# A change to a kernel

A Trainium2 kernel in Tile for eight cores. Each change is traced through the code before it is run; then its result is given, and at the end why.

## The inputs

From the reference program:

~~~python
kernel_name = 'mk_hybrid_d1_jaxref_r4_8af4b9'
~~~

The reference program's inputs, by name, type and shape, before any split over the cores:

~~~text
L0_attn_a_x: bfloat16 [16, 512, 256]
L0_attn_a_w_qkv: bfloat16 [768, 256]
L0_attn_a_w_out: bfloat16 [256, 256]
L0_attn_a_b_out: bfloat16 [256]
L0_attn_b_Wk: bfloat16 [256, 256]
L0_attn_b_bk: bfloat16 [256]
L0_attn_b_gk: bfloat16 [256]
L0_attn_b_betak: bfloat16 [256]
L0_attn_b_Wq: bfloat16 [256, 256]
L0_attn_b_bq: bfloat16 [256]
L0_attn_b_gq: bfloat16 [256]
L0_attn_b_betaq: bfloat16 [256]
L0_attn_b_Wv: bfloat16 [256, 256]
L0_attn_b_bv: bfloat16 [256]
L0_attn_b_gv: bfloat16 [256]
L0_attn_b_betav: bfloat16 [256]
L0_ffn_router_w: bfloat16 [256, 8]
L0_ffn_w1: bfloat16 [256, 1024]
L0_ffn_b1: bfloat16 [1024]
L0_ffn_w2: bfloat16 [1024, 256]
L0_ffn_b2: bfloat16 [256]
~~~

## The kernel

This version passes the check below. Lines that stand in the diff are not repeated here, as marked.

~~~python
import concourse.bass as bass
# ... lines 2 to 7 stand in the diff
ALU = mybir.AluOpType
AX = mybir.AxisListType
P = 128
B = 2
# ... lines 12 to 307 stand in the diff
        every = const.tile([P, 8, B * T * D], BF, name="every")
        with tc.collective(replica_groups=[list(range(8))], shared_outs=[every[:]], sems=1) as cc:
            (recv,) = cc.sems
            cc.remote_dma_broadcast_einops(every[:], mine[:], remote_sem=recv, repeat="R p f -> S p R f")
            cc.wait_inc(recv, 16, acquire=[every[:]])
        ov = out[:, :, :].rearrange("(r b) (t p) c -> p r b t c", r=8, p=P)
        for r in range(8):
            for b in range(B):
                eng = nc.sync if (r + b) % 2 == 0 else nc.scalar
                eng.dma_start(out=ov[:, r, b], in_=every[:, r, b * T * D:(b + 1) * T * D].rearrange("p (t c) -> p t c", t=T))
~~~

## The check

Each version is built for the chip and then run in the instruction-level simulator with its race detector on. The run must end, and the outputs must be finite and agree with the reference within bounds. A version can fail by a data race, a semaphore race, a deadlock, NaN or inf, wrong values, a read of memory that it has not written, or a refusal by the build. The simulator fills memory that was never written with NaN and refuses most reads of bytes that still belong to an earlier tile. Tile gives a tile its slot at its first write; tiles of one tag take their slots in the order in which the code first writes them, while other ready work may be reordered; a deadlock over slots is found when the kernel is built. The race detector takes semaphore waits and drains, with what follows from them, as order. Queue order serves between TensorE's matmuls and transposes, except in the row-tile case below; on another engine it does not order a compute instruction's write after an earlier compute instruction's read, whatever the distance. It also counts as data races, when nothing orders them, two engines on one PSUM bank and 32-partition quadrant, reads included; two matmuls from different row tiles of one tiling mode into one bank and quadrant; and two Pool instructions in which different Q7 cores both read or both write the same 16 partitions, the cores being counted from each operand's start partition. A wait on an engine's compute instruction covers its earlier compute instructions. Most reads of SBUF or PSUM bytes last written under another tensor's name are refused, padding included.

## Change 1, to the kernel above

~~~diff
--- before.py
+++ after.py
@@ -2,6 +2,7 @@
 import concourse.tile as tile
 from concourse import mybir
 from concourse.masks import make_identity
+from contextlib import ExitStack
 BF = mybir.dt.bfloat16
 F32 = mybir.dt.float32
 ACT = mybir.ActivationFunctionType
@@ -12,296 +13,392 @@
 T = 4
 D = 256
 F = 1024
+EPS = 1e-5
 def input_shard_spec():
     return {"L0_attn_a_x": (("core_a", "core_b", "hbm"), None, None)}
 def kernel(tc, ins, outs):
     nc = tc.nc
     I = {k.removeprefix("L0_"): v for k, v in ins.items()}
     out = outs[0]
-    from contextlib import ExitStack
+    V, S, G, PE = nc.vector, nc.scalar, nc.gpsimd, nc.tensor
+    gates, members = {}, {}
+    SETS = {0: "natural_log_exp_and_others", 1: "gelu_apprx_tanh_and_others",
+            2: "natural_log_exp_and_others", 3: "gelu_apprx_tanh_and_others"}
+    order = mybir.DependencyInfo(mybir.DependencyClass.NoSync, mybir.DependencyReason.DATA)
+    def after(a, b):
+        tc.add_manual_dep(a.ins, b.ins.name, order, reason="activation table order")
+    def phased(phase, inst):
+        if phase not in gates:
+            raise AssertionError(phase)
+        after(inst, gates[phase])
+        members.setdefault(phase, []).append(inst)
+        return inst
+    def open_phase(phase):
+        g = S.preload_act_table_set(SETS[phase])
+        for m in members.get(phase - 1, []):
+            after(g, m)
+        if phase - 1 in gates:
+            after(g, gates[phase - 1])
+        gates[phase] = g
     with ExitStack() as es:
         const = es.enter_context(tc.tile_pool(name="const", bufs=1))
         work = es.enter_context(tc.tile_pool(name="work", bufs=2))
-        psum = es.enter_context(tc.tile_pool(name="psum", bufs=3, space=bass.MemoryType.PSUM))
+        psum = es.enter_context(tc.tile_pool(name="psum", bufs=6, space=bass.MemoryType.PSUM))
         psumt = es.enter_context(tc.tile_pool(name="psumt", bufs=2, space=bass.MemoryType.PSUM))
-        V, S, G, PE = nc.vector, nc.scalar, nc.gpsimd, nc.tensor
+        def bank(name):
+            return psum.tile([P, 512], F32, tag="mm", name=name)
+        def tbank(name):
+            return psumt.tile([P, 1024], BF, tag="tr", name=name)
+        open_phase(0)
         x_t = [const.tile([P, T, D], BF, name=f"x{b}") for b in range(B)]
-        for b in range(B):
-            nc.sync.dma_start(out=x_t[b][:], in_=I["attn_a_x"][b].rearrange("(t p) c -> p t c", p=P))
         wq_nat = const.tile([P, 6, D], BF, name="wq_nat")
+        wo_nat = const.tile([P, 2, D], BF, name="wo_nat")
+        w1 = const.tile([P, 2, F], BF, name="w1")
+        w2 = const.tile([P, 8, D], BF, name="w2")
+        rw = const.tile([P, 2, 8], BF, name="rw")
+        wr = const.tile([P, 2, 3, D], BF, name="wr")
+        nc.sync.dma_start(out=x_t[0][:], in_=I["attn_a_x"][0].rearrange("(t p) c -> p t c", p=P))
         nc.scalar.dma_start(out=wq_nat[:], in_=I["attn_a_w_qkv"][:, :].rearrange("(j p) c -> p j c", p=P))
-        wo_nat = const.tile([P, 2, D], BF, name="wo_nat")
+        nc.sync.dma_start(out=x_t[1][:], in_=I["attn_a_x"][1].rearrange("(t p) c -> p t c", p=P))
         nc.scalar.dma_start(out=wo_nat[:], in_=I["attn_a_w_out"][:, :].rearrange("(j p) c -> p j c", p=P))
-        w1 = const.tile([P, 2, F], BF, name="w1")
+        nc.sync.dma_start(out=rw[:], in_=I["ffn_router_w"][:, :].rearrange("(j p) e -> p j e", p=P))
         nc.sync.dma_start(out=w1[:], in_=I["ffn_w1"][:, :].rearrange("(j p) f -> p j f", p=P))
-        w2 = const.tile([P, 8, D], BF, name="w2")
         nc.sync.dma_start(out=w2[:], in_=I["ffn_w2"][:, :].rearrange("(j p) c -> p j c", p=P))
-        rw = const.tile([P, 2, 8], BF, name="rw")
-        nc.sync.dma_start(out=rw[:], in_=I["ffn_router_w"][:, :].rearrange("(j p) e -> p j e", p=P))
-        wkqv = const.tile([P, 2, 768], BF, name="wkqv")
         for i, n in enumerate(("Wk", "Wq", "Wv")):
-            nc.sync.dma_start(out=wkqv[:, :, i * D:(i + 1) * D],
-                              in_=I[f"attn_b_{n}"][:, :].rearrange("(j p) d -> p j d", p=P))
-        vec = const.tile([16, P], BF, name="vec")
-        nc.gpsimd.dma_start(out=vec[0:8, :], in_=I["ffn_b1"][:].rearrange("(r c) -> r c", c=P))
-        for i, n in enumerate(("gk", "gq", "betak", "betaq")):
-            nc.gpsimd.dma_start(out=vec[8 + 2 * i:10 + 2 * i, :], in_=I[f"attn_b_{n}"][:].rearrange("(r c) -> r c", c=P))
-        brow = const.tile([1, 1024], BF, name="brow")
-        for i, n in enumerate(("attn_b_bk", "attn_b_bq", "attn_b_bv", "ffn_b2")):
-            nc.gpsimd.dma_start(out=brow[:, i * D:(i + 1) * D], in_=I[n][:].rearrange("(o c) -> o c", o=1))
-        rows = const.tile([P, 3, D], BF, name="rows")
-        for i, n in enumerate(("attn_a_b_out", "attn_b_gv", "attn_b_betav")):
-            nc.gpsimd.dma_start(out=rows[:, i, :], in_=I[n][:].rearrange("(o c) -> o c", o=1).partition_broadcast(P)
-                                if False else I[n][:].partition_broadcast(P))
+            nc.sync.dma_start(out=wr[:, :, i, :], in_=I[f"attn_b_{n}"][:, :].rearrange("(j p) d -> p j d", p=P))
         ident = const.tile([P, P], BF, name="ident")
         make_identity(nc, ident[:])
-        mask = const.tile([P, 8, 17], F32, name="mask")
+        rows = const.tile([P, 4, D], BF, name="rows")
+        R_BO, R_GV, R_BV, R_B2 = range(4)
+        vec = const.tile([16, P], BF, name="vec")
+        b3 = const.tile([3, D], BF, name="b3")
+        G.dma_start(out=rows[:, R_BO, :], in_=I["attn_a_b_out"][:].partition_broadcast(P))
+        mask = const.tile([P, 8, 16], F32, name="mask")
         V.memset(mask[:], 1.0)
         G.affine_select(out=mask[:], in_=mask[:], compare_op=ALU.is_ge, fill=0.0, base=0,
-                        pattern=[[-16, 8], [0, 17]], channel_multiplier=1)
+                        pattern=[[-16, 8], [0, 16]], channel_multiplier=1)
         G.affine_select(out=mask[:], in_=mask[:], compare_op=ALU.is_ge, fill=0.0, base=15,
-                        pattern=[[16, 8], [0, 17]], channel_multiplier=-1)
+                        pattern=[[16, 8], [0, 16]], channel_multiplier=-1)
+        def late_vectors():
+            G.dma_start(out=vec[0:8, :], in_=I["ffn_b1"][:].rearrange("(r c) -> r c", c=P))
+            G.dma_start(out=rows[:, R_B2, :], in_=I["ffn_b2"][:].partition_broadcast(P))
+            for i, n in enumerate(("gk", "gq", "betak")):
+                G.dma_start(out=vec[8 + 2 * i:10 + 2 * i, :],
+                            in_=I[f"attn_b_{n}"][:].rearrange("(r c) -> r c", c=P))
+            for i, n in enumerate(("bv", "bk", "bq")):
+                G.dma_start(out=b3[i:i + 1, :], in_=I[f"attn_b_{n}"][:].rearrange("(o c) -> o c", o=1))
+            G.dma_start(out=rows[:, R_GV, :], in_=I["attn_b_gv"][:].partition_broadcast(P))
+            G.dma_start(out=rows[:, R_BV, :], in_=I["attn_b_betav"][:].partition_broadcast(P))
         ones_row = const.tile([1, P], BF, name="ones_row")
         V.memset(ones_row[:], 1.0)
-        mhalf = const.tile([P, 16], F32, name="mhalf")
+        mhalf = const.tile([P, T], F32, name="mhalf")
         V.memset(mhalf[:], -0.5)
-        pv = psumt.tile([P, 1024], BF, tag="tr", name="pv")
-        PE.transpose(pv[:, 0:16], vec[:], ident[0:16, 0:16])
-        cvec = const.tile([P, 16], F32, name="cvec")
-        V.tensor_copy(cvec[:], pv[:, 0:16])
+        eps_c = const.tile([P, 1], F32, name="eps_c")
+        V.memset(eps_c[:], EPS)
+        avg = const.tile([P, P], BF, name="avg")
+        V.memset(avg[:], 1.0 / D)
+        va = [const.tile([P, T, 2, 129], BF, name=f"va{b}") for b in range(B)]
+        vb = [const.tile([P, T, 258], BF, name=f"vb{b}") for b in range(B)]
+        for b in range(B):
+            V.memset(va[b][:, :, :, 128:129], 1.0)
+            V.memset(vb[b][:, :, 256:258], 1.0)
         wqT = const.tile([P, 2, 768], BF, name="wqT")
         woT = const.tile([P, 2, D], BF, name="woT")
-        for j in range(2):
-            pt = psumt.tile([P, 1024], BF, tag="tr", name="pt")
-            for i in range(6):
-                PE.transpose(pt[:, i * P:(i + 1) * P], wq_nat[:, i, j * P:(j + 1) * P], ident[:])
-            S.copy(wqT[:, j, :], pt[:, 0:768])
-        pt = psumt.tile([P, 1024], BF, tag="tr", name="pt")
-        for j in range(2):
-            for i in range(2):
-                PE.transpose(pt[:, j * D + i * P:j * D + (i + 1) * P], wo_nat[:, i, j * P:(j + 1) * P], ident[:])
-        S.copy(woT[:].rearrange("p a b -> p (a b)"), pt[:, 0:512])
-        def rstd_of(mv, n, tag):
-            r = work.tile([P, n], F32, tag=f"rs{tag}", name=f"rs{tag}")
-            V.tensor_scalar(r[:], mv[:, :, 1], 1e-5, None, op0=ALU.add)
-            r2 = work.tile([P, n], F32, tag=f"rr{tag}", name=f"rr{tag}")
-            G.tensor_tensor(r2[:], r[:], mhalf[:, 0:n], op=ALU.pow)
-            return r2
-        def layernorm(x, tag):
-            mv = work.tile([P, T, 2], F32, tag="mv", name="mv")
-            for t in range(T):
-                st = work.tile([P, 6], F32, tag="st", name="st", bufs=6)
+        def prep_qkv():
+            for j in range(2):
+                pt = tbank("ptw")
+                for i in range(6):
+                    PE.transpose(pt[:, i * P:(i + 1) * P], wq_nat[:, i, j * P:(j + 1) * P], ident[:])
+                S.copy(wqT[:, j, :], pt[:, 0:768])
+        def prep_out():
+            pt = tbank("pto")
+            for j in range(2):
+                for i in range(2):
+                    PE.transpose(pt[:, j * D + i * P:j * D + (i + 1) * P], wo_nat[:, i, j * P:(j + 1) * P], ident[:])
+            S.copy(woT[:].rearrange("p a b -> p (a b)"), pt[:, 0:512])
+        cvec = const.tile([P, 20], F32, name="cvec")
+        gkq = const.tile([P, 2], F32, name="gkq")
+        bkq = const.tile([P, 2], F32, name="bkq")
+        wc = const.tile([P, 2, 3, D], BF, name="wc")
+        b3c = const.tile([3, D], BF, name="b3c")
+        def prep_b1():
+            pv = tbank("pv")
+            PE.transpose(pv[:, 0:16], vec[:], ident[0:16, 0:16])
+            V.tensor_copy(cvec[:, 0:14], pv[:, 0:14])
+        def prep_attn_b():
+            s = work.tile([P, 6], F32, tag="wsum", name="wsum")
+            wv6 = wr[:].rearrange("p j i d -> p (j i) d")
+            V.tensor_reduce(s[:], wv6, axis=AX.X, op=ALU.add)
+            m = work.tile([P, 6], F32, tag="wmean", name="wmean")
+            V.tensor_scalar(m[:], s[:], 1.0 / D, None, op0=ALU.mult)
+            wc6 = wc[:].rearrange("p j i d -> p (j i) d")
+            for k in range(6):
+                V.tensor_scalar(wc6[:, k, :], wv6[:, k, :], m[:, k:k + 1], None, op0=ALU.subtract)
+            sb = work.tile([3, 1], F32, tag="bsum", name="bsum")
+            V.tensor_reduce(sb[:], b3[:], axis=AX.X, op=ALU.add)
+            mb = work.tile([3, 1], F32, tag="bmean", name="bmean")
+            V.tensor_scalar(mb[:], sb[:], 1.0 / D, None, op0=ALU.mult)
+            V.tensor_scalar(b3c[:], b3[:], mb[:, 0:1], None, op0=ALU.subtract)
+            pv = tbank("pv3")
+            for j in range(2):
+                PE.transpose(pv[:, 4 * j:4 * j + 3], b3c[:, j * P:(j + 1) * P], ident[0:3, 0:3])
+            V.tensor_copy(cvec[:, 14:20].rearrange("p (j i) -> p j i", j=2),
+                          pv[:, 0:8].rearrange("p (j i) -> p j i", j=2)[:, :, 0:3])
+            V.tensor_tensor(gkq[:], cvec[:, 8:10], cvec[:, 10:12], op=ALU.mult)
+            V.tensor_tensor(bkq[:], cvec[:, 12:14], cvec[:, 10:12], op=ALU.mult)
+        def rstd_act(dst, src, n, phase, scale=1.0):
+            l = work.tile([P, n], F32, tag=f"ln{n}", name="lnv", bufs=3)
+            phased(phase, S.activation(l[:], src, ACT.Ln, bias=eps_c[:, 0:1], scale=scale))
+            phased(phase, S.activation(dst, l[:], ACT.Exp, scale=-0.5))
+        def layernorm(x, tag, phase=None):
+            mv = work.tile([P, T, 2], F32, tag="mv", name="mv", bufs=4)
+            for t in range(T):
+                st = work.tile([P, 6], F32, tag="st", name="st", bufs=8)
                 V.bn_stats(st[:], x[:, t, :])
                 V.bn_aggr(mv[:, t, :], st[:])
-            r = rstd_of(mv, T, "ln")
+            r = work.tile([P, T], F32, tag="rs", name="rs", bufs=4)
+            if phase is None:
+                ve = work.tile([P, T], F32, tag="ve", name="ve", bufs=4)
+                V.tensor_scalar(ve[:], mv[:, :, 1], EPS, None, op0=ALU.add)
+                G.tensor_tensor(r[:], ve[:], mhalf[:], op=ALU.pow)
+            else:
+                rstd_act(r[:], mv[:, :, 1], T, phase)
             xn = work.tile([P, T, D], BF, tag=f"xn{tag}", name="xn")
             for t in range(T):
                 V.tensor_scalar(xn[:, t, :], x[:, t, :], mv[:, t, 0:1], r[:, t:t + 1],
                                 op0=ALU.subtract, op1=ALU.mult)
             return xn
-        def transpose_tok(xn):
-            pt = psumt.tile([P, 2, T * P], BF, tag="tr", name="pt")
+        def transpose_tok(xn, eng):
+            pt = tbank("pt")
             for t in range(T):
                 for j in range(2):
-                    PE.transpose(pt[:, j, t * P:(t + 1) * P], xn[:, t, j * P:(j + 1) * P], ident[:])
-            xT = work.tile([P, 2, T * P], BF, tag="xT", name="xT", bufs=3)
-            V.tensor_copy(xT[:], pt[:])
+                    PE.transpose(pt[:, j * 512 + t * P:j * 512 + (t + 1) * P], xn[:, t, j * P:(j + 1) * P], ident[:])
+            xT = work.tile([P, 2, T * P], BF, tag="xT", name="xT", bufs=4)
+            flat = xT[:].rearrange("p j t -> p (j t)")
+            if eng is S:
+                S.copy(flat, pt[:])
+            else:
+                V.tensor_copy(flat, pt[:])
             return xT
-        vaug = [const.tile([P, T, 16, 17], BF, name=f"vaug{b}") for b in range(B)]
-        for b in range(B):
-            G.memset(vaug[b][:], 1.0)
-        vb = [const.tile([P, T, 258], BF, name=f"vb{b}") for b in range(B)]
-        for b in range(B):
-            G.memset(vb[b][:], 1.0)
         st_x = [x_t[b] for b in range(B)]
         def attn_a(b):
             x = st_x[b]
-            xn = layernorm(x, "a")
-            xT = transpose_tok(xn)
+            xn = layernorm(x, "a", 0)
+            xT = transpose_tok(xn, S)
             xb = work.tile([P, T, D], BF, tag="xb", name="xb")
-            G.tensor_tensor(xb[:], x[:], rows[:, 0:1, :].to_broadcast([P, T, D]), op=ALU.add)
-            pq = psum.tile([P, 2, 512], F32, tag="mm", name="pq")
+            G.tensor_tensor(xb[:], x[:], rows[:, R_BO:R_BO + 1, :].to_broadcast([P, T, D]), op=ALU.add)
+            k = work.tile([P, T, D], BF, tag="k", name="k")
+            for h in range(2):
+                pk, pv = bank("pk"), bank("pv")
+                for ps, lo in ((pk, 256), (pv, 512)):
+                    for u in range(2):
+                        t = 2 * h + u
+                        for j in range(2):
+                            PE.matmul(ps[:, u * D:(u + 1) * D], lhsT=xT[:, j, t * P:(t + 1) * P],
+                                      rhs=wqT[:, j, lo:lo + D], start=(j == 0), stop=(j == 1))
+                e = work.tile([P, 512], BF, tag="e", name="e", bufs=4)
+                phased(0, S.activation(e[:], pk[:], ACT.Exp))
+                e1 = work.tile([P, 512], BF, tag="e1", name="e1", bufs=4)
+                V.tensor_scalar(e1[:], e[:], 1.0, None, op0=ALU.min)
+                V.scalar_tensor_tensor(k[:, 2 * h:2 * h + 2, :].rearrange("p u c -> p (u c)"), in0=pk[:], scalar=1.0,
+                                       in1=e1[:], op0=ALU.add, op1=ALU.max)
+                S.copy(va[b][:, 2 * h:2 * h + 2, :, 0:128], pv[:].rearrange("p (u g c) -> p u g c", u=2, g=2))
+            qT = work.tile([P, 2, 512], BF, tag="qT", name="qT")
             for m in range(2):
+                pq = bank("pq")
                 for j in range(2):
-                    PE.matmul(pq[:, m, :], lhsT=wqT[:, j, m * P:(m + 1) * P], rhs=xT[:, j, :],
+                    PE.matmul(pq[:], lhsT=wqT[:, j, m * P:(m + 1) * P], rhs=xT[:, j, :],
                               start=(j == 0), stop=(j == 1))
-            e = work.tile([P, 2, 512], BF, tag="eq", name="eq")
-            S.activation(e[:], pq[:], ACT.Exp)
-            e1 = work.tile([P, 2, 512], BF, tag="e1", name="e1")
-            V.tensor_scalar(e1[:], e[:], 1.0, None, op0=ALU.min)
-            qT = work.tile([P, 2, 512], BF, tag="qT", name="qT")
-            V.scalar_tensor_tensor(qT[:], in0=pq[:], scalar=1.0, in1=e1[:], op0=ALU.add, op1=ALU.max)
-            k = work.tile([P, T, D], BF, tag="k", name="k")
-            for h in range(2):
-                pk = psum.tile([P, 2, 512], F32, tag="mm", name="pk")
-                for u in range(2):
-                    t = 2 * h + u
-                    for j in range(2):
-                        PE.matmul(pk[:, u, :], lhsT=xT[:, j, t * P:(t + 1) * P], rhs=wqT[:, j, 256:768],
-                                  start=(j == 0), stop=(j == 1))
-                ek = work.tile([P, 2, D], BF, tag="ek", name="ek")
-                S.activation(ek[:], pk[:, :, 0:D], ACT.Exp)
-                ek1 = work.tile([P, 2, D], BF, tag="ek1", name="ek1")
-                V.tensor_scalar(ek1[:], ek[:], 1.0, None, op0=ALU.min)
-                V.scalar_tensor_tensor(k[:, 2 * h:2 * h + 2, :], in0=pk[:, :, 0:D], scalar=1.0, in1=ek1[:],
-                                       op0=ALU.add, op1=ALU.max)
-                for u in range(2):
-                    S.copy(vaug[b][:, 2 * h + u, :, 0:16],
-                           pk[:, u, D:512].rearrange("p (h m) -> p h m", m=16))
-            pkv = psum.tile([P, 2, 512], F32, tag="mm", name="pkv")
+                e = work.tile([P, 512], BF, tag="e", name="e", bufs=4)
+                phased(0, S.activation(e[:], pq[:], ACT.Exp))
+                e1 = work.tile([P, 512], BF, tag="e1", name="e1", bufs=4)
+                V.tensor_scalar(e1[:], e[:], 1.0, None, op0=ALU.min)
+                V.scalar_tensor_tensor(qT[:, m, :], in0=pq[:], scalar=1.0, in1=e1[:], op0=ALU.add, op1=ALU.max)
+            pkv = bank("pkv")
             for g in range(2):
                 for t in range(T):
-                    PE.matmul(pkv[:, g, 0:136], lhsT=k[:, t, g * P:(g + 1) * P],
-                              rhs=vaug[b][:, t, 8 * g:8 * g + 8, :].rearrange("p h m -> p (h m)"),
+                    PE.matmul(pkv[:, g * 129:(g + 1) * 129], lhsT=k[:, t, g * P:(g + 1) * P], rhs=va[b][:, t, g, :],
                               start=(t == 0), stop=(t == T - 1))
-            kvbd = work.tile([P, 2, 136], BF, tag="kvbd", name="kvbd")
-            for g in range(2):
-                V.tensor_tensor(kvbd[:, g, :], pkv[:, g, 0:136], mask[:].rearrange("p h m -> p (h m)"), op=ALU.mult)
+            pkvv = pkv[:, 0:258].rearrange("p (g c) -> p g c", g=2)
+            kvbd = work.tile([P, 2, 128], BF, tag="kvbd", name="kvbd")
+            V.tensor_tensor(kvbd[:], pkvv[:, :, 0:128],
+                            mask[:].rearrange("p h m -> p (h m)").unsqueeze(1).to_broadcast([P, 2, 128]), op=ALU.mult)
+            ksbd = work.tile([P, 2, 8], BF, tag="ksbd", name="ksbd")
+            V.tensor_tensor(ksbd[:], pkvv[:, :, 128:129].to_broadcast([P, 2, 8]),
+                            mask[:, :, 0].unsqueeze(1).to_broadcast([P, 2, 8]), op=ALU.mult)
+            pd = bank("pd")
+            for t in range(T):
+                for g in range(2):
+                    PE.matmul(pd[:, t * 16 + g * 8:t * 16 + g * 8 + 8], lhsT=qT[:, g, t * P:(t + 1) * P],
+                              rhs=ksbd[:, g, :], start=True, stop=True)
+            den = work.tile([P, 64], F32, tag="den", name="den")
+            V.tensor_scalar(den[:], pd[:, 0:64], 1e-6, None, op0=ALU.add)
+            z = work.tile([P, 64], F32, tag="z", name="z")
+            V.reciprocal(z[:], den[:])
             at = work.tile([P, T, D], BF, tag="at", name="at")
             for h in range(2):
-                pn = psum.tile([P, 2, 512], F32, tag="mm", name="pn")
+                pn = bank("pn")
                 for u in range(2):
                     t = 2 * h + u
                     for g in range(2):
-                        PE.matmul(pn[:, u, g * 136:(g + 1) * 136], lhsT=qT[:, g, t * P:(t + 1) * P],
+                        PE.matmul(pn[:, u * D + g * P:u * D + (g + 1) * P], lhsT=qT[:, g, t * P:(t + 1) * P],
                                   rhs=kvbd[:, g, :], start=True, stop=True)
-                pnv = pn[:, :, 0:272].rearrange("p u (h m) -> p u h m", m=17)
-                den = work.tile([P, 2, 16], F32, tag="den", name="den")
-                V.tensor_scalar(den[:], pnv[:, :, :, 16], 1e-6, None, op0=ALU.add)
-                z = work.tile([P, 2, 16], F32, tag="z", name="z")
-                V.reciprocal(z[:], den[:])
-                V.tensor_tensor(at[:, 2 * h:2 * h + 2, :].rearrange("p u (h m) -> p u h m", m=16),
-                                pnv[:, :, :, 0:16], z[:].unsqueeze(3).to_broadcast([P, 2, 16, 16]), op=ALU.mult)
-            aT = transpose_tok(at)
+                V.tensor_tensor(at[:, 2 * h:2 * h + 2, :].rearrange("p u (h m) -> p (u h) m", m=16),
+                                pn[:].rearrange("p (a m) -> p a m", m=16),
+                                z[:, 32 * h:32 * h + 32].unsqueeze(2).to_broadcast([P, 32, 16]), op=ALU.mult)
+            aT = transpose_tok(at, S)
             x1 = work.tile([P, T, D], BF, tag="x1", name="x1")
-            po = psum.tile([P, T, D], F32, tag="mm", name="po")
+            for h in range(2):
+                po = bank("po")
+                for u in range(2):
+                    t = 2 * h + u
+                    for j in range(2):
+                        PE.matmul(po[:, u * D:(u + 1) * D], lhsT=aT[:, j, t * P:(t + 1) * P], rhs=woT[:, j, :],
+                                  start=(j == 0), stop=(j == 1))
+                V.tensor_tensor(x1[:, 2 * h:2 * h + 2, :].rearrange("p u c -> p (u c)"), po[:],
+                                xb[:, 2 * h:2 * h + 2, :].rearrange("p u c -> p (u c)"), op=ALU.add)
+            st_x[b] = x1
+        def ffn(b, tag, phase):
+            x = st_x[b]
+            xn = layernorm(x, "f", phase - 1 if b == 0 else None)
+            if phase not in gates:
+                open_phase(phase)
+            xT = transpose_tok(xn, V)
+            pr = bank("pr")
             for t in range(T):
                 for j in range(2):
-                    PE.matmul(po[:, t, :], lhsT=aT[:, j, t * P:(t + 1) * P], rhs=woT[:, j, :],
-                              start=(j == 0), stop=(j == 1))
-            V.tensor_tensor(x1[:], po[:], xb[:], op=ALU.add)
-            st_x[b] = x1
-        def ffn(b, tag):
-            x = st_x[b]
-            xn = layernorm(x, "f")
-            xT = transpose_tok(xn)
-            pr = psum.tile([P, T, 8], F32, tag="mm", name="pr")
-            for t in range(T):
-                for j in range(2):
-                    PE.matmul(pr[:, t, :], lhsT=xT[:, j, t * P:(t + 1) * P], rhs=rw[:, j, :],
+                    PE.matmul(pr[:, t * 8:(t + 1) * 8], lhsT=xT[:, j, t * P:(t + 1) * P], rhs=rw[:, j, :],
                               start=(j == 0), stop=(j == 1))
             top = work.tile([P, T, 8], F32, tag="top", name="top")
             for t in range(T):
-                V.max(top[:, t, :], pr[:, t, :])
+                V.max(top[:, t, :], pr[:, t * 8:(t + 1) * 8])
             dl = work.tile([P, 2, T], F32, tag="dl", name="dl")
-            V.tensor_tensor(dl[:, 0, :], top[:, :, 0], top[:, :, 1], op=ALU.subtract)
-            V.tensor_tensor(dl[:, 1, :], top[:, :, 1], top[:, :, 0], op=ALU.subtract)
+            G.tensor_tensor(dl[:, 0, :], top[:, :, 0], top[:, :, 1], op=ALU.subtract)
+            G.tensor_tensor(dl[:, 1, :], top[:, :, 1], top[:, :, 0], op=ALU.subtract)
             th = work.tile([P, 2, T], F32, tag="th", name="th")
-            S.activation(th[:], dl[:], ACT.Tanh, scale=0.5)
+            phased(phase, S.activation(th[:], dl[:], ACT.Tanh, scale=0.5))
             pw = work.tile([P, 2, T], F32, tag="pw", name="pw")
-            V.tensor_scalar(pw[:], th[:], 0.5, 0.5, op0=ALU.mult, op1=ALU.add)
+            G.tensor_scalar(pw[:], th[:], 0.5, 0.5, op0=ALU.mult, op1=ALU.add)
             sc = work.tile([P, T], F32, tag="sc", name="sc")
-            V.tensor_tensor(sc[:], pw[:, 0, :], pw[:, 1, :], op=ALU.add)
+            G.tensor_tensor(sc[:], pw[:, 0, :], pw[:, 1, :], op=ALU.add)
+            sb2 = work.tile([P, T, D], BF, tag="sb2", name="sb2")
+            G.tensor_tensor(sb2[:], rows[:, R_B2:R_B2 + 1, :].to_broadcast([P, T, D]),
+                            sc[:].unsqueeze(2).to_broadcast([P, T, D]), op=ALU.mult)
+            xs = work.tile([P, T, D], BF, tag="xs", name="xs")
+            G.tensor_tensor(xs[:], sb2[:], x[:], op=ALU.add)
             hT = work.tile([P, 8, 512], BF, tag="hT", name="hT")
-            for f2 in range(4):
-                ph = psum.tile([P, 2, 512], F32, tag="mm", name="ph")
-                for u in range(2):
-                    f = 2 * f2 + u
-                    for j in range(2):
-                        PE.matmul(ph[:, u, :], lhsT=w1[:, j, f * P:(f + 1) * P], rhs=xT[:, j, :],
-                                  start=(j == 0), stop=(j == 1))
-                    S.activation(hT[:, f, :], ph[:, u, :], ACT.Gelu_apprx_tanh, bias=cvec[:, f:f + 1])
+            for f in range(8):
+                ph = bank("ph")
+                for j in range(2):
+                    PE.matmul(ph[:], lhsT=w1[:, j, f * P:(f + 1) * P], rhs=xT[:, j, :],
+                              start=(j == 0), stop=(j == 1))
+                phased(phase, S.activation(hT[:, f, :], ph[:], ACT.Gelu_apprx_tanh, bias=cvec[:, f:f + 1]))
             x2 = work.tile([P, T, D], BF, tag="x2" + tag, name="x2")
             for h in range(2):
-                py = psum.tile([P, 2, 512], F32, tag="mm", name="py")
+                py = bank("py")
                 for u in range(2):
                     t = 2 * h + u
                     for f in range(8):
-                        PE.matmul(py[:, u, 0:D], lhsT=hT[:, f, t * P:(t + 1) * P], rhs=w2[:, f, :],
-                                  start=(f == 0), stop=False)
-                    PE.matmul(py[:, u, 0:D], lhsT=ones_row[:], rhs=brow[:, 768:1024], start=False, stop=True)
-                    V.scalar_tensor_tensor(x2[:, t, :], in0=py[:, u, 0:D], scalar=sc[:, t:t + 1], in1=x[:, t, :],
-                                           op0=ALU.mult, op1=ALU.add)
+                        PE.matmul(py[:, u * D:(u + 1) * D], lhsT=hT[:, f, t * P:(t + 1) * P], rhs=w2[:, f, :],
+                                  start=(f == 0), stop=(f == 7))
+                    V.scalar_tensor_tensor(x2[:, t, :], in0=py[:, u * D:(u + 1) * D], scalar=sc[:, t:t + 1],
+                                           in1=xs[:, t, :], op0=ALU.mult, op1=ALU.add)
             st_x[b] = x2
         def attn_b(b):
             x = st_x[b]
-            xn = layernorm(x, "b")
-            xT = transpose_tok(xn)
+            xn = layernorm(x, "b", None if b == 0 else 2)
+            xT = transpose_tok(xn, S)
+            p1 = work.tile([P, T, D], BF, tag="p1", name="p1")
+            G.tensor_tensor(p1[:], x[:], xn[:], op=ALU.add)
             pre = work.tile([P, T, D], BF, tag="pre", name="pre")
-            G.tensor_tensor(pre[:], x[:], xn[:], op=ALU.add)
-            y = work.tile([P, T, 768], BF, tag="y", name="y")
-            mv = work.tile([P, T, 3, 2], F32, tag="mvb", name="mvb")
-            for t in range(T):
-                py = psum.tile([P, 1024], F32, tag="mm", name="pyb")
-                for lo, hi in ((0, 512), (512, 768)):
-                    for j in range(2):
-                        PE.matmul(py[:, lo:hi], lhsT=xT[:, j, t * P:(t + 1) * P], rhs=wkqv[:, j, lo:hi],
-                                  start=(j == 0), stop=False)
-                    PE.matmul(py[:, lo:hi], lhsT=ones_row[:], rhs=brow[:, lo:hi], start=False, stop=True)
-                S.copy(y[:, t, :], py[:, 0:768])
-                for i in range(3):
-                    st = work.tile([P, 6], F32, tag="st", name="st", bufs=6)
-                    V.bn_stats(st[:], y[:, t, i * D:(i + 1) * D])
-                    V.bn_aggr(mv[:, t, i, :], st[:])
-            r = rstd_of(mv[:].rearrange("p t i s -> p (t i) s"), 12, "b")
-            yn = work.tile([P, T, 512], BF, tag="yn", name="yn")
-            v1 = work.tile([P, T, D], BF, tag="v1", name="v1")
-            for t in range(T):
-                for i in range(3):
-                    dst = yn[:, t, i * D:(i + 1) * D] if i < 2 else v1[:, t, :]
-                    V.tensor_scalar(dst, y[:, t, i * D:(i + 1) * D], mv[:, t, i, 0:1],
-                                    r[:, 3 * t + i:3 * t + i + 1], op0=ALU.subtract, op1=ALU.mult)
-            v2 = work.tile([P, T, D], BF, tag="v2", name="v2")
-            G.tensor_tensor(v2[:], v1[:], rows[:, 1:2, :].to_broadcast([P, T, D]), op=ALU.mult)
-            G.tensor_tensor(vb[b][:, :, 0:D], v2[:], rows[:, 2:3, :].to_broadcast([P, T, D]), op=ALU.add)
+            G.tensor_tensor(pre[:], p1[:], rows[:, R_BV:R_BV + 1, :].to_broadcast([P, T, D]), op=ALU.add)
             kq = work.tile([P, 2, 2, 512], BF, tag="kq", name="kq")
             for i in range(2):
-                pt = psumt.tile([P, 2, T * P], BF, tag="tr", name="pt")
-                for t in range(T):
+                pp = []
+                sq = work.tile([P, 2, 512], BF, tag="sq", name="sq")
+                for m in range(2):
+                    ps = bank("pkq")
                     for j in range(2):
-                        PE.transpose(pt[:, j, t * P:(t + 1) * P], yn[:, t, i * D + j * P:i * D + (j + 1) * P], ident[:])
-                for j in range(2):
-                    V.tensor_scalar(kq[:, i, j, :], pt[:, j, :], cvec[:, 8 + 2 * i + j:9 + 2 * i + j],
-                                    cvec[:, 12 + 2 * i + j:13 + 2 * i + j], op0=ALU.mult, op1=ALU.add)
+                        PE.matmul(ps[:], lhsT=wc[:, j, i, m * P:(m + 1) * P], rhs=xT[:, j, :],
+                                  start=(j == 0), stop=(j == 1))
+                    S.activation(sq[:, m, :], ps[:], ACT.Square, bias=cvec[:, 15 + 3 * m + i:16 + 3 * m + i])
+                    pp.append(ps)
+                pss = bank("pss")
+                for m in range(2):
+                    PE.matmul(pss[:], lhsT=avg[:], rhs=sq[:, m, :], start=(m == 0), stop=(m == 1))
+                rb = work.tile([P, 512], F32, tag="rb", name="rb")
+                rstd_act(rb[:], pss[:], 512, 2)
+                for m in range(2):
+                    bias = cvec[:, 15 + 3 * m + i:16 + 3 * m + i]
+                    if i == 1:
+                        V.scalar_tensor_tensor(kq[:, 1, m, :], in0=pp[m][:], scalar=bias, in1=rb[:],
+                                               op0=ALU.add, op1=ALU.mult)
+                    else:
+                        k1 = work.tile([P, 512], F32, tag="k1", name="k1")
+                        V.scalar_tensor_tensor(k1[:], in0=pp[m][:], scalar=bias, in1=rb[:],
+                                               op0=ALU.add, op1=ALU.mult)
+                        V.tensor_scalar(kq[:, 0, m, :], k1[:], gkq[:, m:m + 1], bkq[:, m:m + 1],
+                                        op0=ALU.mult, op1=ALU.add)
+            for h in range(2):
+                pv = bank("pvb")
+                ss = work.tile([P, 2], F32, tag="ss", name="ss")
+                for u in range(2):
+                    t = 2 * h + u
+                    for j in range(2):
+                        PE.matmul(pv[:, u * D:(u + 1) * D], lhsT=xT[:, j, t * P:(t + 1) * P], rhs=wc[:, j, 2, :],
+                                  start=(j == 0), stop=False)
+                    PE.matmul(pv[:, u * D:(u + 1) * D], lhsT=ones_row[:], rhs=b3c[0:1, :], start=False, stop=True)
+                for u in range(2):
+                    junk = work.tile([P, D], BF, tag="junk", name="junk")
+                    S.activation(junk[:], pv[:, u * D:(u + 1) * D], ACT.Square, accum_out=ss[:, u:u + 1])
+                rv = work.tile([P, 2], F32, tag="rv", name="rv")
+                rstd_act(rv[:], ss[:], 2, 2, scale=1.0 / D)
+                for u in range(2):
+                    V.scalar_tensor_tensor(vb[b][:, 2 * h + u, 0:D], in0=pv[:, u * D:(u + 1) * D], scalar=rv[:, u:u + 1],
+                                           in1=rows[:, R_GV, :], op0=ALU.mult, op1=ALU.mult)
             x3 = work.tile([P, T, D], BF, tag="x3", name="x3")
             nm = work.tile([P, T], F32, tag="nm", name="nm")
-            for h in range(2):
-                ps = psum.tile([P, 2, 512], F32, tag="mm", name="ps")
+            ri = work.tile([P, T], F32, tag="ri", name="ri")
+            for h in range(2):
                 pr = work.tile([P, 2, 512], BF, tag="pr", name="prb")
                 for u in range(2):
                     t = 2 * h + u
+                    ps = bank("psc")
                     for j in range(2):
-                        PE.matmul(ps[:, u, :], lhsT=kq[:, 0, j, t * P:(t + 1) * P], rhs=kq[:, 1, j, :],
+                        PE.matmul(ps[:], lhsT=kq[:, 0, j, t * P:(t + 1) * P], rhs=kq[:, 1, j, :],
                                   start=(j == 0), stop=(j == 1))
-                V.tensor_reduce(nm[:, 2 * h:2 * h + 2], ps[:], axis=AX.X, op=ALU.max, negate=True)
-                for u in range(2):
-                    S.activation(pr[:, u, :], ps[:, u, :], ACT.Exp, bias=nm[:, 2 * h + u:2 * h + u + 1])
-                pt = psumt.tile([P, 2, T, P], BF, tag="tr", name="ptp")
+                    V.tensor_reduce(nm[:, t:t + 1], ps[:], axis=AX.X, op=ALU.max, negate=True)
+                    phased(2, S.activation(pr[:, u, :], ps[:], ACT.Exp, bias=nm[:, t:t + 1]))
+                pt = tbank("ptp")
                 for u in range(2):
                     for L in range(T):
-                        PE.transpose(pt[:, u, L, :], pr[:, u, L * P:(L + 1) * P], ident[:])
+                        PE.transpose(pt[:, u * 512 + L * P:u * 512 + (L + 1) * P], pr[:, u, L * P:(L + 1) * P], ident[:])
                 pT = work.tile([P, 2, T, P], BF, tag="pT", name="pT")
-                V.tensor_copy(pT[:], pt[:])
-                pav = psum.tile([P, 2, 512], F32, tag="mm", name="pav")
-                for u in range(2):
+                V.tensor_copy(pT[:].rearrange("p u l t -> p (u l t)"), pt[:])
+                for u in range(2):
+                    t = 2 * h + u
+                    pav = bank("pav")
                     for L in range(T):
-                        PE.matmul(pav[:, u, 0:257], lhsT=pT[:, u, L, :], rhs=vb[b][:, L, 0:257],
+                        PE.matmul(pav[:, 0:257], lhsT=pT[:, u, L, :], rhs=vb[b][:, L, 0:257],
                                   start=(L == 0), stop=(L == T - 1))
-                ri = work.tile([P, 2], F32, tag="ri", name="ri")
-                V.reciprocal(ri[:], pav[:, :, 256])
-                for u in range(2):
-                    t = 2 * h + u
-                    V.scalar_tensor_tensor(x3[:, t, :], in0=pav[:, u, 0:D], scalar=ri[:, u:u + 1], in1=pre[:, t, :],
+                    V.reciprocal(ri[:, t:t + 1], pav[:, 256:257])
+                    V.scalar_tensor_tensor(x3[:, t, :], in0=pav[:, 0:D], scalar=ri[:, t:t + 1], in1=pre[:, t, :],
                                            op0=ALU.mult, op1=ALU.add)
             st_x[b] = x3
-        for b in range(B):
-            attn_a(b)
-        for b in range(B):
-            ffn(b, "m")
-        for b in range(B):
-            attn_b(b)
-        for b in range(B):
-            ffn(b, "o")
+        prep_qkv()
+        attn_a(0)
+        late_vectors()
+        prep_out()
+        attn_a(1)
+        prep_b1()
+        ffn(0, "m", 1)
+        prep_attn_b()
+        ffn(1, "m", 1)
+        open_phase(2)
+        attn_b(0)
+        attn_b(1)
+        ffn(0, "o", 3)
+        ffn(1, "o", 3)
         mine = const.tile([P, B * T * D], BF, name="mine")
         for b in range(B):
             G.tensor_copy(mine[:, b * T * D:(b + 1) * T * D], st_x[b][:].rearrange("p t c -> p (t c)"))
~~~

### Trace

**Step 1. The diff, hunk by hunk.**
- The imports gain ExitStack, and `EPS` is named.
- Phase helpers are added: `phased`, `open_phase`, `gates`, `members`, NoSync edges and `preload_act_table_set`.
- Pools: `psum` goes to 6 buffers through `bank` ([P,512] F32) and `psumt` stays at 2 through `tbank` ([P,1024] BF).
- Loads are reordered. `wkqv` becomes `wr`, `brow` becomes `b3` plus a fourth row of `rows`, and `vec` is filled in `late_vectors`.
- Constants: `mask` is 16 wide; `eps_c`, `avg`, `va` and `vb` are new or refilled.
- Weight prep: `prep_qkv`, `prep_out`, `prep_b1` and `prep_attn_b`, with `cvec` 20 wide.
- Bodies: `layernorm` has two forms. `attn_a` has a separate denominator, `ffn` folds b2, and `attn_b` normalises from centred weights.
- The call order at the end is changed.

**Step 2. PSUM space and slots.** A [P,512] F32 tile is 2048 bytes, one bank, and so is [P,1024] BF. Six and two make eight banks, the whole of PSUM. Can slots of "mm" deadlock? The widest holding is in `attn_b`: two `pkq` tiles live while `pss` is written, so three banks. The next trip takes three more, six in all, and the first trip's readers wait on nothing later. In `attn_a`, `pk` and `pv` take two per h. Every reader of a bank needs only tiles written earlier in code, so the slots are released.

**Step 3. The gates.** `open_phase(0)` comes first. `ffn(0,"m",1)` calls `layernorm(x, "f", 0)` before `open_phase(1)`, so its Ln and Exp are in `members[0]`, as are those of both `attn_a` calls. `ffn(1)` gets `None` and uses the Pool pow. `open_phase(2)` stands after both FFNs. In `attn_b(0)` the layernorm is `None`, and in `attn_b(1)` it is 2. `ffn(0,"o",3)` uses phase 2 for its layernorm and then opens 3. Can an edge run against the code? `after(inst, gates[phase])` and `after(g, m)` both name an earlier instruction second, and no phase-p member is created after gate p+1. No cycle exists. Copy and Square are not phased; the Trainium skill's ScalarE page says that cheap functions appear in every set, and lists Square among those with a ULP budget of 1.

**Step 4. `va`, `vb`, `mask`.** `va` has column 128 set by memset and 0:128 by `S.copy` for h = 0, 1, covering t = 0..3. The matmul reads 129 columns, all written. `vb` has 256:258 by memset and 0:256 by `V.scalar_tensor_tensor` for all four t; the matmul reads 0:257. Closed by those writes.

**Step 5. `pkv`, `pd`, `pn`.** `pkv` for g=0 finishes t=0..3 before g=1 starts at column 129, so the second start clears only the bits of a finished group. `pd` writes t*16+g*8 up to column 64, and `den` reads 0:64. `z[:, 32*h:32*h+32]` indexes (u, 16 heads), matching `at`. Both inputs of each VectorE op include at most one from PSUM. The values agree with the old form.

**Step 6. `attn_b` algebra.** Subtracting each row mean of the weights and the mean of the bias makes the projection centred. `avg` = 1/256 gives the variance over channels in every partition. The bias index is 15+3m+i: m=0, i=0 gives 15, and i=1 gives 16; m=1 gives 18 and 19. `b3` rows are bv, bk, bq, and column 14+3j+i matches, so 15 is bk for j=0. `betaq` is gone: with k tokens as rows and softmax over q columns, k·betaq is constant along a row and cancels. `gkq` = gk·gq and `bkq` = betak·gq are right. `betav` moved into `pre`, valid because softmax weights sum to one.

**Step 7. `ffn` folding.** `xs` = x + sc·b2, then `py*sc + xs`. It equals the former sum. Pool operands `top`, `dl`, `pw` and `sb2` are in SBUF, so no Pool op touches PSUM.

**Step 8. `vec`, row by row.** Question: is all of `vec` written before it is read? The tile is `vec = const.tile([16, P], ...)`. Writers: `vec[0:8, :]` from `ffn_b1`, then `for i, n in enumerate(("gk", "gq", "betak"))` writes `vec[8 + 2 * i:10 + 2 * i, :]`: i=0 writes 8:10, i=1 writes 10:12, i=2 writes 12:14. The fourth name, `betaq`, formerly wrote 14:16 and is removed. No memset covers `vec`. Rows 14 and 15 have no writer.

The reader is `PE.transpose(pv[:, 0:16], vec[:], ident[0:16, 0:16])`, which names all 16 partitions. So TensorE reads two rows of 128 elements that nothing has written, and `vec` is in a bufs=1 pool with its own slot, so the bytes hold NaN fill.

Does `V.tensor_copy(cvec[:, 0:14], pv[:, 0:14])` close it? It drops output columns 14 and 15 only after the read. The Trainium skill's TensorE page describes the transpose as a MATMUL with identity, out = in.T @ identity. If the products are formed, NaN·0 from rows 14 and 15 reaches every column; if the mode moves values through untouched, the NaN stays in columns 14 and 15. Either way the read of unwritten rows takes place on every schedule, in `prep_b1`, before the first Gelu.

**Step 9. `pv3` and `b3`.** `b3` rows 0..2 are all written. The transposes write columns 4j..4j+2, an odd count of 2-byte elements starting on a 4-byte boundary, so by the Trainium skill's PSUM page the slot after the third gets zero. The reader takes `[:, :, 0:3]`, so column 3 is not used. `b3c[0:1, :]` is on partition 0 with `ones_row`. Harmless.

**Step 10. Remaining places.** `rows` has four rows, each with a DMA. `wc` is written for k=0..5. `late_vectors` is called before `prep_b1` and both FFNs. `ri` and `nm` are written per column before use. The collective end is unchanged. No further fault is found.

**Step 11. Weighing.** The one fault is the transpose over `vec[:]` with rows 14:16 lacking a writer after `betaq` was dropped. It is met on every schedule. The forecast is a refusal as a read of memory never written; NaN spreading through `cvec` into the Gelu bias is the second form it could take. A pass remains possible only if the transpose moves the NaN unseen into columns that nobody reads.

Verdict before the run: it reads memory that it has not written, or goes out of bounds (chance of passing: 22 in 100).

### Result

The version read memory that it had not written, or went out of bounds.

~~~text
concourse.bass_interp.WorkerFailure: Worker process crashed during simulation: 1 (exit code 1), 2 (exit code 1), 3 (exit code 1), 4 (exit code 1), 5 (exit code 1), 6 (exit code 1), 7 (exit code 1), 8 (exit code 1)
Worker 1 raised RuntimeError: Attempt to read data for sbuf tensor woT_155 (id: 28) accessed memory that's uninitialized
(The other workers' errors are in this exception's `raised`, and on stderr.)
~~~

## Trying a fix

Worker 1 reports a read of the SBUF tensor `woT_155` (id 28) while it is uninitialized. `woT` has one writer, the `S.copy` in `prep_out()`. The change's new call order runs `attn_a(0)`, `late_vectors()`, `prep_out()`, so the `po` matmuls of `attn_a(0)` name `rhs=woT[:, j, :]` before any write exists in the code. Tile orders a later write after that read, and cannot supply data to it. The repair must put the writer first: `prep_out()` moves ahead of `attn_a(0)`. The same slip, a read without an earlier writer, stands in `prep_b1`: the transpose names all 16 rows of `vec`, while rows 14 and 15 lost theirs with `betaq`. Narrowing it to 14 rows mends that, as `cvec[:, 0:14]` takes only 14 columns.

~~~diff
--- before.py
+++ after.py
@@ -124,5 +124,5 @@
         def prep_b1():
             pv = tbank("pv")
-            PE.transpose(pv[:, 0:16], vec[:], ident[0:16, 0:16])
+            PE.transpose(pv[:, 0:14], vec[0:14, :], ident[0:14, 0:14])
             V.tensor_copy(cvec[:, 0:14], pv[:, 0:14])
         def prep_attn_b():
@@ -387,7 +387,7 @@
             st_x[b] = x3
         prep_qkv()
+        prep_out()
         attn_a(0)
         late_vectors()
-        prep_out()
         attn_a(1)
         prep_b1()
~~~

Both halves of `woT` are written before `attn_a(0)` reads them, and the `vec` transpose names only rows filled by `late_vectors()`. `pto` now takes its "tr" slot after the two `ptw` tiles, whose copies need nothing later, so no slot deadlock arises. The transpose writes 14 columns, an even count. What remains is a fault further on that the stop at `woT` hid, in the table gates, the odd `pv3` transposes or the new algebra; none shows in the code. Chance of passing: 82 in 100.

The patched version passed the check.

The pass confirms that `woT` now has its writer ahead of batch 0's reads; the patched version was not run on a chip. The move cures that fault. Batch 0's transposes now take their "tr" slots after `pto`. It gives up the placing of `prep_out()` behind `attn_a(0)` and `late_vectors()`, while the rest of the change stays. The `vec` hunk removes the read of rows 14 and 15, but its need for this check is not proven.

## Why change 1 failed

The deciding rule, from Tile's tracking of dependencies by access history, is that a read traced before any write has no producer to wait for. In the kernel before the change the output-weight transposes and their copy stood inline, ahead of every `attn_a` call, and that order protected these lines. A chip would be harmed too (not run): batch 0 would be projected through stale SBUF bytes, with no error.

The trace in hindsight. The outcome was forecast rightly but by a wrong cause: the trace blamed `vec`, and the run stopped at another tensor. Step 10, "No further fault is found", is false: it placed `late_vectors` in the call order but never placed `prep_out`. Step 11, "The one fault is the transpose over `vec[:]`", is false for the same reason.

Step 8's count holds: the loop writes 8:14, and rows 14 and 15 have no writer. The patched version no longer reads them, so its pass does not settle whether that read alone would have failed the check.

To carry over. When inline preparation becomes functions called in a chosen order, list for each tile the call that first writes it and the call that first reads it; in Tile a read traced before its write gets no wait for that write.
